# A change to a kernel

A Trainium2 kernel in raw Bass. Each change is traced through the code before it is run; then its result is given, and at the end why.

## The inputs

From the reference program:

~~~python
kernel_name = 'mk_seq_preln_d4_jaxref_r8_4e0b3b'
~~~

The reference program's inputs, by name, type and shape:

~~~text
L0_attn_x: float32 [16, 512, 128]
L0_attn_qkv_w: float32 [128, 384]
L0_attn_qkv_b: float32 [384]
L0_attn_out_w: float32 [128, 128]
L0_attn_out_b: float32 [128]
L0_attn_norm1_w: float32 [128]
L0_attn_norm2_w: float32 [128]
L0_attn_mlp_w1: float32 [128, 512]
L0_attn_mlp_b1: float32 [512]
L0_attn_mlp_w2: float32 [512, 128]
L0_attn_mlp_b2: float32 [128]
L0_ffn_W_r: float32 [128, 128]
L0_ffn_W_k: float32 [128, 128]
L0_ffn_W_v: float32 [128, 128]
L0_ffn_mu_r: float32 [128]
L0_ffn_mu_k: float32 [128]
L1_attn_Wq: float32 [128, 16, 64]
L1_attn_Wkv_down: float32 [128, 32]
L1_attn_Wk_up: float32 [32, 16, 64]
L1_attn_Wv_up: float32 [32, 16, 64]
L1_attn_Wout: float32 [16, 64, 128]
L1_ffn_router_w0: float32 [128, 32]
L1_ffn_wg0: float32 [32, 128, 64]
L1_ffn_wu0: float32 [32, 128, 64]
L1_ffn_wd0: float32 [32, 64, 128]
L1_ffn_router_w1: float32 [128, 32]
L1_ffn_wg1: float32 [32, 128, 64]
L1_ffn_wu1: float32 [32, 128, 64]
L1_ffn_wd1: float32 [32, 64, 128]
L2_attn_Wq: float32 [128, 128]
L2_attn_bq: float32 [128]
L2_attn_Wk: float32 [128, 128]
L2_attn_bk: float32 [128]
L2_attn_Wv: float32 [128, 128]
L2_attn_bv: float32 [128]
L2_attn_Wo: float32 [128, 128]
L2_attn_bo: float32 [128]
L2_ffn_router_w: float32 [8, 128]
L2_ffn_expert_weights: float32 [8, 128, 128]
L3_attn_norm_w: float32 [128]
L3_attn_in_proj_w: float32 [772, 128]
L3_attn_conv_w: float32 [512, 4]
L3_attn_conv_b: float32 [512]
L3_attn_dt_bias: float32 [4]
L3_attn_A_log: float32 [4]
L3_attn_D_param: float32 [4]
L3_attn_gate_w: float32 [256]
L3_attn_out_proj_w: float32 [128, 256]
L3_ffn_gamma1: float32 [128]
L3_ffn_Wq: float32 [128, 128]
L3_ffn_bq: float32 [128]
L3_ffn_Wdown: float32 [128, 64]
L3_ffn_bdown: float32 [64]
L3_ffn_Wup: float32 [64, 256]
L3_ffn_bup: float32 [256]
L3_ffn_Wo: float32 [128, 128]
L3_ffn_bo: float32 [128]
L3_ffn_gamma2: float32 [128]
L3_ffn_Wg: float32 [128, 8]
L3_ffn_bg: float32 [8]
L3_ffn_We: float32 [8, 128, 128]
~~~

## The kernel

This version passes the check below. Parts that the changes do not touch are left out, as marked.

~~~python
from contextlib import ExitStack
import numpy as np
import concourse.bass as bass
from concourse import mybir
ALU = mybir.AluOpType
ACT = mybir.ActivationFunctionType
AX = mybir.AxisListType.X
F32 = mybir.dt.float32
BF16 = mybir.dt.bfloat16
U32 = mybir.dt.uint32
SEQS, T, D = 16, 512, 128
TAPS = 4
PAD = TAPS - 1
P = 128
NT = T // P
PAIR = (0, 1)
H = 16
DH = D // H
# ... lines 19 to 21 left out
NE1, HID = 32, 64
NE2 = 8
# ... lines 24 to 28 left out
def program(nc, dram, x_in, out, scratch):
    with ExitStack() as ctx:
        def sb(name, shape, dt=F32):
            return ctx.enter_context(nc.sbuf_tensor(name, shape, dt))
# ... lines 33 to 35 left out
        W = {name: sb("w_" + name, list(dram[name].shape), dram[name].dtype)[:] for name in resident}
# ... lines 37 to 42 left out
        X = pair_sb("x", [P, NT, D])
# ... lines 44 to 54 left out
        NMAX = [sb(f"nmax{i}", [P, HG]) for i in range(4)]
# ... lines 56 to 64 left out
        bank = [ctx.enter_context(nc.psum_tensor(f"bank{i}", [P, 512], F32)) for i in range(8)]
        def pb(q, b):
            return bank[4 * q + b][:]
        def pb3(q, b, n=4):
            return bank[4 * q + b][:].rearrange("p (t d) -> p t d", t=n)
        at = 0
# ... lines 71 to 75 left out
        class Signals(dict):
            def __missing__(self, name):
                if len(self) == len(pool_of_signals):
                    pool_of_signals.append(ctx.enter_context(nc.semaphore(f"signal{len(self)}")))
# ... lines 80 to 148 left out
        mo_lg = [cut(q, 0, 8, NE1) for q in PAIR]
        mo_ex = [cut(q, 256, 8, NE1) for q in PAIR]
        mo_m8 = [cut(q, 512, 8, 8) for q in PAIR]
        mo_i8 = [cut(q, 576, 8, 8) for q in PAIR]
        mo_if = [cut(q, 640, 8, 8) for q in PAIR]
        mo_w = [cut(q, 704, 4, 8) for q in PAIR]
        mo_c = [cut(q, 736, 8, NE1) for q in PAIR]
        mo_t = [cut(q, 992, 8, NE1) for q in PAIR]
        mo_c3 = [cut(q, 1248, 8 * 48) for q in PAIR]
        mo_ct = [cut(q, 1632, 512) for q in PAIR]
# ... lines 159 to 178 left out
        ident, ident_b = W["ident"], W["ident_b"]
        sg = Signals()
# ... lines 181 to 184 left out
        with nc.Fori(0, SEQS // 2) as pair:
            for first, last in PARTS:
                sg = Signals()
                with nc.Block(no_gpsimd_drain=True) as block:
                    @block.sync
                    def _(sp):
                        for q in PAIR if first == 0 else ():
                            src = x_in[bass.ds(pair, 1), q].rearrange("b (t p) d -> p (b t) d", p=P)
                            sp.dma_start(X[q][:], src).then_inc(sg[f"x_loaded{q}"], 16)
# ... lines 194 to 218 left out
                        for q in PAIR if last == LAYERS else ():
                            dst = out[bass.ds(pair, 1), q].rearrange("b (t p) d -> p (b t) d", p=P)
                            sp.wait_ge(sg["layers_done"], q + 1)
                            sp.dma_start(dst, X[q][:]).then_inc(sg["x_stored"], 16)
# ... lines 223 to 245 left out
                                    pool.memset(at_stack[m // 2][row:row + 32], 0.0).then_inc(sg["l2_pads"], 1)
                                    pool.wait_ge(sg["l2_pads"], m + 1)
                    @block.vector
# ... lines 249 to 255 stand in the diff
                            dve.wait_ge(sg["dve_order"], chain[0])
                        def rstd():
                            norm[0] += 1
                            dve.wait_ge(sg["rstd_ready"], norm[0])
                        def layernorm_stats(q):
                            for t in range(NT):
                                i = dve.bn_stats(BS[q][:, t], X[q][:, t])
# ... lines 263 to 266 left out
                        def layernorm_apply(q, ready):
                            rstd()
                            for t in range(NT):
                                i = dve.tensor_scalar(A[q][:, t], X[q][:, t], MV[q][:, t, 0:1], RS[q][:, t:t + 1],
# ... lines 271 to 283 left out
                        def attention(tag):
                            def divide(c):
# ... lines 286 to 288 left out
                                dve.tensor_tensor(at_y[q][j], bank[6][:], F[q][:, PAD:],
                                                  ALU.mult).then_inc(sg[tag + "_y"], 1)
                            to_divide = None
                            for unit, block, used, ended in STEPS:
                                if unit is not None:
# ... lines 294 to 297 left out
                                    s = bank[k % 3][:, 0:P * (i + 1) * len(heads)]
# ... lines 299 to 301 left out
                                if block is not None and not on_act(block[0]):
# ... lines 303 to 306 left out
                                    dve.tensor_copy(PT[b % 3][:].rearrange("p t d -> p (t d)"),
                                                    bank[3 + b % 3][:]).then_inc(sg[tag + "_probt_dve"], 1)
                                if block is not None and block[1:] == (0, 0):
# ... lines 310 to 313 left out
                                    dve.reciprocal(at_rec, at_sum[:, c % 2]).then_inc(sg[tag + "_rec"], 1)
# ... lines 315 to 318 left out
                        def l0_attention():
# ... lines 320 to 327 left out
                            for q in PAIR:
                                dve.memset(l0_st[q][:, :, :, H * (DH + 1):], 0.0)
                                for half in range(2):
                                    dve.wait_ge(sg["l0_kv_mm"], 2 * q + half + 1)
                                    kv = pb3(q, 2 + half, 2)
                                    bias = W["l0_bkv"].unsqueeze(1)
# ... lines 334 to 349 left out
                            for q in PAIR:
                                for c in range(NT - 1):
                                    dve.wait_ge(sg["l0_state_mm"], (NT - 1) * q + c + 1)
                                    s_ps = pb(q, c)[:, 0:2 * H * (DH + 1)].rearrange("p (s c) -> p s c", s=2)
                                    bd = W["l0_diag"].unsqueeze(1).broadcast_to([P, 2, H * (DH + 1)])
# ... lines 355 to 361 left out
                            def divide(c):
                                q, j = divmod(c, HG)
                                dve.wait_ge(sg["l0_norm_mm"], c + 1)
                                dve.tensor_scalar(l0_rec, bank[7][:], 1e-6, None, ALU.add).then_inc(sg["l0_norm"], 1)
                                dve.wait_ge(sg["l0_norm"], c + 1)
                                done(dve.reciprocal(l0_rec, l0_rec))
                                dve.tensor_tensor(l0_y[q][j], l0_y[q][j], l0_rec, ALU.mult).then_inc(sg["l0_ctx"], 1)
                                dve.wait_ge(sg["l0_ctx"], c + 1)
                            for n in range(NT * QUARTETS):
# ... lines 371 to 373 left out
                                dve.tensor_tensor(PT[n % 3][:], bank[n % 3][:].rearrange("p (g t) -> p g t", g=HG),
                                                  W["l0_mask"].unsqueeze(1).broadcast_to([P, HG, P]),
# ... lines 376 to 379 left out
                            for q in PAIR:
                                done(dve.tensor_tensor(HR[q][:], A[q][:],
                                                       W["l0_bo"].unsqueeze(1).broadcast_to([P, NT, D]), ALU.add))
# ... lines 383 to 385 left out
                            for q in PAIR:
                                rms_apply(q, HR[q], B[q], "l0_b2")
                                done(dve.tensor_tensor(X[q][:], X[q][:], HR[q][:], ALU.add))
                                done(dve.tensor_tensor(X[q][:], X[q][:],
                                                       W["l0_b2"].unsqueeze(1).broadcast_to([P, NT, D]), ALU.add))
                            for q in PAIR:
                                dve.wait_ge(sg["l0_mlp_mm"], q + 1)
                                done(dve.tensor_tensor(X[q][:], X[q][:], pb3(q, 1), ALU.add))
                                layernorm_stats(q)
                        def l0_channel_mix():
# ... lines 396 to 408 left out
                            for q in PAIR:
# ... lines 410 to 412 left out
                                done(dve.scalar_tensor_tensor(X[q][:], B[q][:], 0.5, X[q][:], ALU.mult, ALU.add))
                                layernorm_stats(q)
                        def l1_attention():
# ... lines 416 to 423 left out
                            attention("l1")
                            for q in PAIR:
# ... lines 426 to 447 stand in the diff
                            return idx, w
                        def onehots(q, c, tmp, idx, w0, w1, n_e, g):
                            iota = W["iota"][:, 0:n_e].unsqueeze(1).broadcast_to([P, g, n_e])
                            dve.tensor_tensor(c, iota, idx[:, 0:g, 0:1].broadcast_to([P, g, n_e]), ALU.is_equal)
                            done(dve.tensor_tensor(tmp, iota, idx[:, 0:g, 1:2].broadcast_to([P, g, n_e]), ALU.is_equal))
                            dve.tensor_tensor(c, c, w0.unsqueeze(2).broadcast_to([P, g, n_e]), ALU.mult)
                            done(dve.tensor_tensor(tmp, tmp, w1.unsqueeze(2).broadcast_to([P, g, n_e]), ALU.mult))
                            done(dve.tensor_tensor(c, c, tmp, ALU.add))
                        def thirds(c, c3, ready):
                            done(dve.tensor_copy(c3[:, :, 0], c))
                            done(dve.tensor_tensor(c, c, c3[:, :, 0], ALU.subtract))
                            done(dve.tensor_copy(c3[:, :, 1], c))
                            done(dve.tensor_tensor(c, c, c3[:, :, 1], ALU.subtract))
                            dve.tensor_copy(c3[:, :, 2], c).then_inc(sg[ready], 1)
                        def l1_moe():
                            for q in PAIR:
                                layernorm_apply(q, "m_a")
# ... lines 465 to 477 stand in the diff
                                    dve.wait_ge(sg["m_silu"], k + 1)
                                    dve.wait_ge(sg["m_up"], k + 1)
                                    done(dve.tensor_tensor(mo_h[k % 3], mo_silu[k % 3], bank[2 + k % 2][:], ALU.mult))
                                    dve.wait_ge(sg["m_b"], k + 1)
                                    dve.tensor_tensor(mo_h[k % 3], mo_h[k % 3], bank[4 + k % 2][:],
                                                      ALU.mult).then_inc(sg["m_h"], 1)
                            for q in PAIR:
                                dve.wait_ge(sg["m_back_mm"], q + 1)
                                done(dve.tensor_tensor(X[q][:], X[q][:], pb3(q, 0), ALU.add))
                        def l2_attention():
# ... lines 488 to 491 left out
                            for q in PAIR:
                                for s, (bias, table) in enumerate((("l2_bk", "l2_rope_k"), ("l2_bq", "l2_rope_q"))):
                                    dve.wait_ge(sg["l2_qk_mm"], 2 * q + s + 1)
                                    done(dve.scalar_tensor_tensor(at_kq[q][s], pb(q, s), W[bias], W[table],
                                                                  ALU.add, ALU.mult))
                                    thirds(at_kq[q][s].unsqueeze(1), at_parts[q][:, s].unsqueeze(1), "l2_parts")
                                dve.wait_ge(sg["l2_v_mm"], q + 1)
                                dve.memset(at_va[q][:, :, D:], 0.0)
                                dve.tensor_tensor(at_va[q][:, :, 0:D], pb3(q, 2), W["l2_bv"].unsqueeze(1).broadcast_to(
                                    [P, NT, D]), ALU.add).then_inc(sg["l2_v"], 1)
                            attention("l2")
                            for q in PAIR:
                                done(dve.tensor_tensor(X[q][:], X[q][:],
                                                       W["l2_bo"].unsqueeze(1).broadcast_to([P, NT, D]), ALU.add))
                                dve.wait_ge(sg["l2_out_mm"], q + 1)
                                done(dve.tensor_tensor(X[q][:], X[q][:], pb3(q, 1), ALU.add))
                                layernorm_stats(q)
                        def gated_input(q, e, k, tag, used):
                            dve.wait_ge(sg[tag + "_weights"], k + 1)
                            if e >= 2:
                                dve.wait_ge(sg[tag + "_up"], used)
                            dve.tensor_tensor(mo_fb[q][:, e % 2], F[q][:, PAD:], pb(q, 1 + e % 2),
                                              ALU.mult).then_inc(sg[tag + "_fb"], 1)
# ... lines 515 to 549 stand in the diff
                                rms_stats(q, A[q][:], B[q][:])
                            for q in PAIR:
                                rms_apply(q, A[q], B[q], "l3_b")
                            for q in PAIR:
# ... lines 554 to 556 left out
                                done(dve.tensor_tensor(dtr, pb(q, 3)[:, 0:NT * NH3].rearrange("p (t h) -> p t h", t=NT),
                                                       W["l3_dtb"].unsqueeze(1).broadcast_to([P, NT, NH3]), ALU.add))
                                done(dve.tensor_scalar(neg, dtr, -1.0, None, ALU.mult))
                                dve.tensor_tensor(neg, neg, dtr, ALU.min).then_inc(sg["l3_absdt"], 1)
                            for q in PAIR:
# ... lines 562 to 565 left out
                                dve.tensor_tensor(da, dt, neg_a[:].unsqueeze(1).broadcast_to([P, NT, NH3]),
# ... lines 567 to 577 left out
                                for t in range(NT):
                                    xh = ma_xt[q][:, t].rearrange("p (h c) -> p h c", h=NH3)
                                    dve.tensor_tensor(ma_y[q][:, t], ma_xt[q][:, t], W["l3_d"], ALU.mult)
                                    dve.tensor_tensor(ma_xd[q][:, t].rearrange("p (h c) -> p h c", h=NH3), xh,
                                                      sm[:, 2, 4 * t:4 * t + 4].unsqueeze(2).broadcast_to([P, NH3, HP3]),
# ... lines 583 to 585 left out
                                for t in range(NT):
                                    i = dve.tensor_tensor(ma_xt[q][:, t].rearrange("p (h c) -> p h c", h=NH3),
                                                          ma_xd[q][:, t].rearrange("p (h c) -> p h c", h=NH3),
                                                          sm[:, 9, 4 * t:4 * t + 4].unsqueeze(2).broadcast_to([P, NH3, HP3]),
# ... lines 590 to 592 left out
                            for t in range(NT):
                                for q in PAIR:
# ... lines 595 to 597 left out
                                    dve.tensor_tensor(PT[q][:], PR[q][:].rearrange("p (h t) -> p h t", h=NH3),
                                                      pb(q, 1)[:, 0:P].unsqueeze(1).broadcast_to([P, NH3, P]),
                                                      ALU.mult).then_inc(sg["l3_w"], 1)
                                    if t > 0:
                                        ec = sm[:, 7, 4 * t:4 * t + 4].unsqueeze(2).broadcast_to([P, NH3, HP3])
# ... lines 603 to 610 left out
                                    if t < NT - 1:
# ... lines 612 to 616 left out
                                        else:
                                            et = sm[:, 8, 4 * t:4 * t + 4].unsqueeze(2).broadcast_to([P, NH3, HP3])
# ... lines 619 to 633 left out
                        def l3_ffn():
# ... lines 635 to 672 left out
                            def gate(q):
                                lg = mo_lg[q][:, 0:NT, 0:NE2]
# ... lines 675 to 681 left out
                            def gate_weights(q):
                                lg = mo_lg[q][:, 0:NT, 0:NE2]
# ... lines 684 to 703 left out
                            def experts(q, numbers):
                                for e in numbers:
                                    gated_input(q, e, NE2 * q + e, "f", NE2 * q + e - 1)
# ... lines 707 to 714 left out
                            for q in PAIR:
                                if q == 1:
                                    experts(1, range(NE2))
                                dve.wait_ge(sg["f_up"], NE2 * (q + 1))
                                dve.tensor_tensor(X[q][:], X[q][:], pb3(q, 3), ALU.add).then_inc(sg["layers_done"], 1)
# ... lines 720 to 723 left out
                    def _(act):
                        top = [0]
                        def to_f(q, wait, n, ready, scale=1.0, b=0):
                            act.wait_ge(sg[wait], n)
                            act.activation(F[q][:, PAD:], pb(q, b), ACT.Copy, scale=scale).then_inc(sg[ready], 1)
                        def attention(tag):
                            for unit, block, used, ended in STEPS:
                                if unit is not None:
# ... lines 732 to 739 left out
                                    for u, g in enumerate(heads):
                                        e = act.activation(at_pr[k % len(at_pr)][:, u * w:(u + 1) * w],
                                                           bank[k % 3][:, u * w:(u + 1) * w], ACT.Exp,
                                                           bias=NMAX[k % 4][:, u:u + 1],
                                                           accum_out=at_sum[:, c % 2, HG * i + g:HG * i + g + 1])
                                    e.then_inc(sg[tag + "_exp"], 1)
                                if block is not None and on_act(block[0]):
# ... lines 747 to 750 left out
                                    act.activation(PT[b % 3][:].rearrange("p t d -> p (t d)"), bank[3 + b % 3][:],
                                                   ACT.Copy).then_inc(sg[tag + "_probt_act"], 1)
                                if ended is not None:
# ... lines 754 to 756 left out
                                    act.activation(F[ended // HG][:, PAD:], bank[7][:], ACT.Copy
                                                   ).then_inc(sg[tag + "_rec_rows"], 1)
                        def top2_exp(q, ex, w):
                            top[0] += 1
                            act.wait_ge(sg["top_shift"], top[0])
                            act.activation(ex, ex, ACT.Exp)
                            act.activation(w, w, ACT.Exp).then_inc(sg["top_exp"], 1)
                        def l0_attention():
                            for q in PAIR:
                                to_f(q, "l0_turn", q + 1, "l0_f", W["l0_n1"][:, 0:1])
                            for q in PAIR:
                                act.wait_ge(sg["l0_k_mm"], q + 1)
                                act.activation(l0_k[q], pb(q, 0), ACT.Relu, bias=W["l0_bk"][:, 0:1]
                                               ).then_inc(sg["l0_k"], 1)
                                act.wait_ge(sg["l0_q_mm"], q + 1)
                                act.activation(l0_q[q], pb(q, 1), ACT.Relu, bias=W["l0_bq"][:, 0:1]
                                               ).then_inc(sg["l0_q"], 1)
                            for c in range(QUARTETS + 2):
                                if c >= 2:
                                    act.wait_ge(sg["l0_av"], NT * (c - 1))
                                    act.activation(l0_y[(c - 2) // HG][(c - 2) % HG], bank[5 + c % 2][:], ACT.Copy
                                                   ).then_inc(sg["l0_y"], 1)
                                if c < QUARTETS:
                                    q, j = divmod(c, HG)
                                    act.wait_ge(sg["l0_k"], q + 1)
                                    for g in range(HG):
                                        h = HG * g + j
                                        act.activation(l0_km[c % 2][g], l0_k[q], ACT.Copy,
# ... lines 785 to 787 left out
                            for q in PAIR:
                                for m in range(4):
                                    act.wait_ge(sg["l0_up_mm"], 4 * q + m + 1)
                                    act.activation(l0_gelu[q][:, m], pb(q, 2 + m % 2), ACT.Gelu_apprx_tanh,
                                                   bias=W["l0_b1"][:, m:m + 1]).then_inc(sg["l0_gelu"], 1)
# ... lines 793 to 801 left out
                        def l1_attention():
                            for q in PAIR:
                                to_f(q, "l1_turn", q + 1, "l1_f")
                            for q in PAIR:
                                for g in range(HG):
                                    act.wait_ge(sg["l1_q_mm"], q * HG + g + 1)
                                    act.activation(at_q[q][:, g], pb(q, g % 2), ACT.Copy,
                                                   scale=HD1 ** -0.5).then_inc(sg["l1_q"], 1)
                            attention("l1")
# ... lines 811 to 823 stand in the diff
                                    act.wait_ge(sg["m_gate"], k + 1)
# ... lines 825 to 830 stand in the diff
                        def l2_attention():
                            for q in PAIR:
                                to_f(q, "l2_turn", q + 1, "l2_f", b=3)
                            attention("l2")
                        def small_ct(q, tag):
                            act.wait_ge(sg[tag + "_ct_mm"], q + 1)
                            act.activation(mo_ct[q].bitcast(BF16)[0:24, 0:T], pb(q, 2).bitcast(BF16)[0:24, 0:T],
                                           ACT.Copy).then_inc(sg[tag + "_ct"], 1)
                        def l2_moe():
                            for q in PAIR:
# ... lines 841 to 847 stand in the diff
                                to_f(q, "l3_turn_b", q + 1, "l3_f", W["l3_nw"][:, 0:1])
                            for q in PAIR:
                                act.wait_ge(sg["l3_absdt"], q + 1)
                                act.activation(ma_sm[q][:, 10], ma_sm[q][:, 1], ACT.Exp).then_inc(sg["l3_expdt"], 1)
                            for q in PAIR:
                                act.wait_ge(sg["l3_expdt"], q + 1)
                                act.activation(ma_sm[q][:, 1], ma_sm[q][:, 10], ACT.Ln, bias=1.0).then_inc(sg["l3_ln"], 1)
                            for q in PAIR:
                                for c in range(4):
                                    act.wait_ge(sg["l3_xb_mm"], 4 * q + c + 1)
                                    act.activation(ma_xc[q][:, c], pb(q, c % 2), ACT.Silu,
                                                   bias=W["l3_cb"][:, c:c + 1]).then_inc(sg["l3_xc"], 1)
# ... lines 860 to 876 left out
                            for q in PAIR:
                                for c in range(2):
                                    act.wait_ge(sg["l3_yt_mm"], 2 * q + c + 1)
                                    act.activation(ma_xc[q][:, c], pb(q, c), ACT.Copy,
                                                   scale=W["l3_gw"][:, c:c + 1]).then_inc(sg["l3_yt"], 1)
                        def l3_ffn():
                            for q in PAIR:
                                to_f(q, "f_turn", q + 1, "f_f", W["l3f_g1"][:, 0:1])
                            for q in PAIR:
                                act.wait_ge(sg["f_down_mm"], q + 1)
                                act.activation(ht_dt[q][0:64], pb(q, 0)[0:64], ACT.Identity,
                                               bias=W["l3f_bd"][0:64, 0:1]).then_inc(sg["f_dt"], 1)
# ... lines 889 to 891 left out
                            for q in PAIR:
# ... lines 893 to 895 left out
                                act.activation(mo_lg[q][:, 0:NT, 0:NE2], mo_lg[q][:, 0:NT, 0:NE2],
# ... lines 897 to 902 left out
                    def _(pe):
# ... lines 904 to 908 left out
                        def tokens_by(q, b, w, width, at=0, k=P, last=True):
# ... lines 910 to 919 left out
                        def attention(tag, scores, values):
                            for unit, block, used, ended in STEPS:
# ... lines 922 to 935 left out
                                if block is not None:
# ... lines 937 to 941 left out
                                    for g in range(HG):
                                        k, u = unit_of(c, i, g)
                                        at = P * (u * (i + 1) + m)
# ... lines 945 to 971 left out
                        def l0_attention():
# ... lines 973 to 999 left out
                            for n in range(units + 3):
# ... lines 1001 to 1011 left out
                                if 2 <= n < units + 2:
# ... lines 1013 to 1020 left out
                                    for s in range(2 if c else 0):
                                        for g in range(HG):
                                            at = (DH + 1) * (HG * g + j)
                                            pe.matmul(out_of[g], l0_st[q][:, c - 1, s, at:at + 32], l0_qcs[q][:, s, tok],
                                                      start=False, stop=False, skip_group_check=True)
                                    for g in range(HG):
                                        at = (DH + 1) * (H * c + HG * g + j)
# ... lines 1028 to 1106 left out
                        def l1_moe():
                            for q in PAIR:
                                turn(q, A[q], "m_a", q + 1, "m_turn")
# ... lines 1110 to 1126 stand in the diff
                                            pe.wait_ge(sg["m_silu"], k - 1)
                                        pe.matmul(bank[k % 2][:], W["mo_wg"][:, n * P:(n + 1) * P], F[q][:, PAD:], start=True,
                                                  stop=True).then_inc(sg["m_gate"], 1)
                                        if k >= 2:
                                            pe.wait_ge(sg["m_h"], k - 1)
                                        pe.matmul(bank[2 + k % 2][:], W["mo_wu"][:, n * P:(n + 1) * P], F[q][:, PAD:],
                                                  start=True, stop=True).then_inc(sg["m_up"], 1)
                                        g, p = n // (NE1 // 2), n % (NE1 // 2)
                                        pe.matmul(bank[4 + k % 2][:], W["sel32"][:, p * P:(p + 1) * P],
                                                  mo_ct[q].bitcast(BF16)[0:96, g * T:(g + 1) * T], start=True,
                                                  stop=True).then_inc(sg["m_b"], 1)
                                    if n >= 2:
                                        k = q * NE1 + n - 2
                                        pe.wait_ge(sg["m_h"], k + 1)
                                        pe.matmul(bank[6 + q][:], W["mo_wd"][:, (n - 2) * P:(n - 1) * P], mo_h[k % 3],
                                                  start=(n == 2), stop=(n == NE1 + 1),
# ... lines 1143 to 1148 left out
                        def l2_attention():
# ... lines 1150 to 1167 left out
                            for q in PAIR:
                                pe.wait_ge(sg["l2_y"], 2 * HG)
                                for t in range(NT):
                                    for j in range(HG):
                                        i = pe.matmul(pb3(q, 1)[:, t], at_y[q][j][:, t * P:(t + 1) * P],
# ... lines 1173 to 1187 stand in the diff
                                                  stop=(e == NE2), skip_group_check=True)
                                i.then_inc(sg[tag + "_up"], 1)
                        def small_turn(q, tag):
                            pe.wait_ge(sg[tag + "_c3"], q + 1)
                            c3 = mo_c3[q][:, 0:NT * 12].bitcast(BF16).rearrange("p (g e) -> p g e", e=24)
                            for t in range(NT):
                                i = pe.transpose(pb(q, 2).bitcast(BF16)[0:24, t * P:(t + 1) * P], c3[:, t], ident_b)
                            i.then_inc(sg[tag + "_ct_mm"], 1)
                        def l2_moe():
                            for q in PAIR:
                                turn(q, A[q], "n_a", q + 1, "n_turn")
                            for q in PAIR:
                                pe.wait_ge(sg["n_f"], q + 1)
# ... lines 1201 to 1211 stand in the diff
                            for q in PAIR:
                                pe.wait_ge(sg["l3_f"], q + 1)
                                tokens_by(q, 3, W["l3_win"][:, 768:772], NH3).then_inc(sg["l3_dt_mm"], 1)
# ... lines 1215 to 1244 left out
                            for t in range(NT):
                                tok = slice(t * P, (t + 1) * P)
                                for q in PAIR:
# ... lines 1248 to 1256 left out
                                    pe.matmul(pb(q, 0), W["neg_tri"],
                                              sm[:, 3, NH3 * t:NH3 * (t + 1)].unsqueeze(2).broadcast_to([P, NH3, P]),
                                              start=False, stop=False, skip_group_check=True)
                                    pe.matmul(pb(q, 0), ident_b, W["mask_tb"].unsqueeze(1).broadcast_to([P, NH3, P]),
# ... lines 1261 to 1300 left out
                        def l3_ffn():
# ... lines 1302 to 1319 left out
                            def gate(q):
                                turn(q, B[q], "f_b2", q + 1, "f_turn3")
                                pe.wait_ge(sg["f_f3"], q + 1)
# ... lines 1323 to 1329 stand in the diff
                            output(1)
                            pe.wait_ge(sg["f_ct"], 1)
                            experts(0, (0, 1, 2))
                            gate(1)
                            experts(0, (3, 4, 5))
                            small_turn(1, "f")
                            experts(0, (6, 7, 8))
                            pe.wait_ge(sg["f_ct"], 2)
                            experts(1, range(NE2 + 1))
# ... lines 1339 to 1341 left out
                numbers = sorted(s.num for s in pool_of_signals)
                assert numbers == list(range(numbers[0], numbers[-1] + 1)), numbers
                nc.vector.sem_clear(range(numbers[0], numbers[-1] + 1))
# ... lines 1345 to 1350 left out
def unit_of(c, i, g):
    n, heads = next((n, heads) for n, (tile, heads) in enumerate(UNITS) if tile == i and g in heads)
    return len(UNITS) * c + n, heads.index(g)
def last_block(k):
    c, n = divmod(k, len(UNITS))
    return len(BLOCKS) * c + BLOCKS.index((UNITS[n][0], UNITS[n][0]))
# ... lines 1357 to 1367 left out
    ended = [u[0] // len(BLOCKS) if u and u[1:] == BLOCKS[-1] else None for u in used]
    return list(zip(made + [None] * AV_LAG, turned + [None] * AV_LAG, used, ended))
AV_LAG = 2
# ... lines 1371 to 1376 stand in the diff
def tables():
    f4 = np.float32
# ... lines 1379 to 1381 left out
    c = {"ident": np.eye(P, dtype=f4), "ident_b": np.eye(P).astype(bf)}
# ... lines 1383 to 1397 left out
    c["iota"] = np.broadcast_to(np.arange(NE1), (P, NE1)).astype(f4)
# ... lines 1399 to 1405 left out
    sel32 = np.zeros((3, NE1, NE1 // 2, P))
    for p in range(NE1 // 2):
# ... lines 1408 to 1410 left out
    sel8 = np.zeros((3, NE2, NE2, P))
    for e in range(NE2):
# ... lines 1413 to 1415 left out
def kernel(**inputs):
# ... lines 1417 to 1446 left out
    for s in "gu":
        a["mo_w" + s] = np.concatenate([g[f"L1_ffn_w{s}{i}"].transpose(1, 0, 2).reshape(D, -1) for i in range(2)], 1)
# ... lines 1449 to 1483 left out
~~~

## The check

Each version is built for the chip and then run in the instruction-level simulator with its race detector on. The run must end, and the outputs must be finite and agree with the reference within bounds. A version can fail by a data race, a semaphore race, a deadlock, NaN or inf, wrong values, a read of memory that it has not written, or a refusal by the build. The simulator fills memory that was never written with NaN and refuses most reads of bytes that still belong to an earlier tile. The race detector takes semaphore waits and drains, with what follows from them, as order. Queue order serves between TensorE's matmuls and transposes, except in the row-tile case below; on another engine it does not order a compute instruction's write after an earlier compute instruction's read, whatever the distance. It also counts as data races, when nothing orders them, two engines on one PSUM bank and 32-partition quadrant, reads included; two matmuls from different row tiles of one tiling mode into one bank and quadrant; and two Pool instructions in which different Q7 cores both read or both write the same 16 partitions, the cores being counted from each operand's start partition. A wait on an engine's compute instruction covers its earlier compute instructions. Most reads of SBUF or PSUM bytes last written under another tensor's name are refused, padding included.

## Change 1, to the kernel above

~~~diff
--- before.py
+++ after.py
@@ -249,7 +249,7 @@
                     def _(dve):
                         chain = [0]
                         norm = [0]
-                        counts = {}
+                        tops = [0]
                         def done(ins):
                             chain[0] += 1
                             ins.then_inc(sg["dve_order"], 1)
@@ -426,22 +426,23 @@
                                 dve.wait_ge(sg["l1_out_mm"], q + 1)
                                 done(dve.tensor_tensor(X[q][:], X[q][:], pb3(q, 2), ALU.add))
                                 layernorm_stats(q)
-                        def top2(q, lg, n_e, groups, renorm):
-                            m8, i8, idx, w = mo_m8[q], mo_i8[q].bitcast(U32), mo_if[q], mo_w[q]
+                        def top2(q, lg, groups):
+                            m8, i8 = mo_m8[q], mo_i8[q].bitcast(U32)
                             for r in range(groups):
                                 i = dve.max(m8[:, r], lg[:, r])
                             done(i)
                             for r in range(groups):
                                 i = dve.max_index(i8[:, r], m8[:, r], lg[:, r])
                             done(i)
-                            g = groups
+                        def top2_weights(q, lg, n_e, g):
+                            m8, i8, idx, w = mo_m8[q], mo_i8[q].bitcast(U32), mo_if[q], mo_w[q]
                             ex = mo_ex[q][:, 0:g, 0:n_e]
                             dve.tensor_tensor(ex, lg, m8[:, 0:g, 0:1].broadcast_to([P, g, n_e]), ALU.subtract)
                             dve.tensor_tensor(w[:, 3, 0:g], m8[:, 0:g, 1], m8[:, 0:g, 0],
                                               ALU.subtract).then_inc(sg["top_shift"], 1)
                             done(dve.tensor_copy(idx[:, 0:g], i8[:, 0:g]))
-                            counts["top"] = counts.get("top", 0) + 1
-                            dve.wait_ge(sg["top_exp"], counts["top"])
+                            tops[0] += 1
+                            dve.wait_ge(sg["top_exp"], tops[0])
                             done(dve.tensor_reduce(w[:, 0, 0:g], ex, AX, ALU.add))
                             done(dve.reciprocal(w[:, 0, 0:g], w[:, 0, 0:g]))
                             done(dve.tensor_tensor(w[:, 1, 0:g], w[:, 0, 0:g], w[:, 3, 0:g], ALU.mult))
@@ -465,13 +466,22 @@
                             for q in PAIR:
                                 dve.wait_ge(sg["m_logits_mm"], q + 1)
                                 done(dve.tensor_copy(mo_lg[q], pb(q, 1)[:, 0:8 * NE1].rearrange("p (g e) -> p g e", g=8)))
-                                idx, w = top2(q, mo_lg[q], NE1, 8, False)
+                            def find(q):
+                                top2(q, mo_lg[q], 8)
+                            def weigh(q):
+                                idx, w = top2_weights(q, mo_lg[q], NE1, 8)
                                 done(dve.tensor_scalar(w[:, 0:2], w[:, 0:2], 0.5, None, ALU.mult))
-                                onehots(q, mo_c[q], mo_t[q], idx, w[:, 0], w[:, 1], NE1, 8)
+                            def place(q):
+                                onehots(q, mo_c[q], mo_t[q], mo_if[q], mo_w[q][:, 0], mo_w[q][:, 1], NE1, 8)
                                 thirds(mo_c[q], mo_c3[q].bitcast(BF16).rearrange("p (g s e) -> p g s e", s=3, e=NE1),
                                        "m_c3")
+                            find(0)
+                            weigh(0)
+                            place(0)
                             for q in PAIR:
                                 for n in range(NE1):
+                                    if q == 0 and n in MOE_ROUTING:
+                                        (find, weigh, place)[MOE_ROUTING.index(n)](1)
                                     k = q * NE1 + n
                                     if k >= 3:
                                         dve.wait_ge(sg["m_down"], k - 2)
@@ -515,35 +525,51 @@
                         def l2_moe():
                             for q in PAIR:
                                 layernorm_apply(q, "n_a")
-                            for q in PAIR:
+                            def find(q):
                                 lg = mo_lg[q][:, 0:NT, 0:NE2]
                                 dve.wait_ge(sg["n_logits_mm"], q + 1)
                                 done(dve.tensor_copy(lg, pb(q, 1)[:, 0:NT * NE2].rearrange("p (t e) -> p t e", t=NT)))
-                                idx, w = top2(q, lg, NE2, NT, True)
-                                p0, p1, t2 = w[:, 0, 0:NT], w[:, 1, 0:NT], w[:, 2, 0:NT]
-                                t3 = w[:, 3, 0:NT]
-                                done(dve.tensor_tensor(t2, p0, p1, ALU.add))
-                                done(dve.tensor_scalar(t2, t2, 1e-6, None, ALU.add))
-                                done(dve.reciprocal(t2, t2))
-                                w0, w1 = w[:, 0, 4:8], w[:, 1, 4:8]
-                                dve.tensor_tensor(w0, p0, t2, ALU.mult)
-                                done(dve.tensor_tensor(w1, p1, t2, ALU.mult))
+                                top2(q, lg, NT)
+                            def weigh(q):
+                                idx, w = top2_weights(q, mo_lg[q][:, 0:NT, 0:NE2], NE2, NT)
+                                p0, p1, total, bias = (w[:, r, 0:NT] for r in range(4))
+                                w0, w1 = w[:, 0, NT:2 * NT], w[:, 1, NT:2 * NT]
+                                done(dve.tensor_tensor(total, p0, p1, ALU.add))
+                                done(dve.tensor_scalar(total, total, 1e-6, None, ALU.add))
+                                done(dve.reciprocal(total, total))
+                                dve.tensor_tensor(w0, p0, total, ALU.mult)
+                                done(dve.tensor_tensor(w1, p1, total, ALU.mult))
                                 dve.tensor_tensor(p0, p0, w0, ALU.mult)
                                 done(dve.tensor_tensor(p1, p1, w1, ALU.mult))
-                                done(dve.tensor_tensor(t3, p0, p1, ALU.add))
-                                done(dve.tensor_tensor(X[q][:], X[q][:], t3.unsqueeze(2).broadcast_to([P, NT, D]),
+                                done(dve.tensor_tensor(bias, p0, p1, ALU.add))
+                                done(dve.tensor_tensor(X[q][:], X[q][:], bias.unsqueeze(2).broadcast_to([P, NT, D]),
                                                        ALU.add))
-                                c = mo_c[q][:, 0:NT, 0:NE2]
-                                onehots(q, c, mo_t[q][:, 0:NT, 0:NE2], idx, w0, w1, NE2, NT)
+                            def place(q):
+                                c, w = mo_c[q][:, 0:NT, 0:NE2], mo_w[q]
+                                onehots(q, c, mo_t[q][:, 0:NT, 0:NE2], mo_if[q], w[:, 0, NT:2 * NT],
+                                        w[:, 1, NT:2 * NT], NE2, NT)
                                 thirds(c, mo_c3[q][:, 0:NT * 12].bitcast(BF16).rearrange("p (g s e) -> p g s e", s=3, e=NE2),
                                        "n_c3")
-                            for e in range(NE2):
-                                for q in PAIR:
-                                    gated_input(q, e, 2 * e + q, "n", 2 * (e - 2) + q + 1)
-                            for q in PAIR:
-                                dve.wait_ge(sg["n_up"], 2 * NE2 - 1 + q)
+                            def experts(q, numbers):
+                                for e in numbers:
+                                    gated_input(q, e, NE2 * q + e, "n", NE2 * q + e - 1)
+                            def add(q):
+                                dve.wait_ge(sg["n_up"], NE2 * (q + 1))
                                 done(dve.tensor_tensor(X[q][:], X[q][:], pb3(q, 3), ALU.add))
                                 layernorm_stats(q)
+                            find(0)
+                            weigh(0)
+                            place(0)
+                            find(1)
+                            experts(0, (0, 1))
+                            weigh(1)
+                            experts(0, (2, 3, 4))
+                            place(1)
+                            experts(0, (5, 6, 7))
+                            experts(1, (0, 1))
+                            add(0)
+                            experts(1, range(2, NE2))
+                            add(1)
                         def l3_mamba():
                             for q in PAIR:
                                 layernorm_apply(q, None)
@@ -811,13 +837,12 @@
                         def l1_moe():
                             for q in PAIR:
                                 to_f(q, "m_turn", q + 1, "m_f")
-                            for q in PAIR:
-                                top2_exp(q, mo_ex[q], mo_w[q][:, 3])
-                            for q in PAIR:
-                                for g in range(2):
-                                    act.wait_ge(sg["m_ct_mm"], 2 * q + g + 1)
-                                    act.activation(mo_ct[q].bitcast(BF16)[0:96, g * T:(g + 1) * T],
-                                                   pb(q, 2 + g).bitcast(BF16)[0:96, 0:T], ACT.Copy).then_inc(sg["m_ct"], 1)
+                            def combine_weights(q):
+                                act.wait_ge(sg["m_ct_mm"], q + 1)
+                                act.activation(mo_ct[q].bitcast(BF16)[0:96, :], bank[7][:].bitcast(BF16)[0:96, :],
+                                               ACT.Copy).then_inc(sg["m_ct"], 1)
+                            top2_exp(0, mo_ex[0], mo_w[0][:, 3])
+                            combine_weights(0)
                             for q in PAIR:
                                 for n in range(NE1):
                                     k = q * NE1 + n
@@ -825,6 +850,10 @@
                                     if k >= 3:
                                         act.wait_ge(sg["m_h"], k - 2)
                                     act.activation(mo_silu[k % 3], bank[k % 2][:], ACT.Silu).then_inc(sg["m_silu"], 1)
+                                    if k == MOE_ROUTING[1] - 1:
+                                        top2_exp(1, mo_ex[1], mo_w[1][:, 3])
+                                    if k == MOE_TURN:
+                                        combine_weights(1)
                             for q in PAIR:
                                 act.wait_ge(sg["m_down"], NE1 * (q + 1))
                                 act.activation(mo_acc[q], bank[6 + q][:], ACT.Copy).then_inc(sg["m_acc"], 1)
@@ -841,7 +870,6 @@
                                 to_f(q, "n_turn", q + 1, "n_f")
                             for q in PAIR:
                                 top2_exp(q, mo_ex[q][:, 0:NT, 0:NE2], mo_w[q][:, 3, 0:NT])
-                            for q in PAIR:
                                 small_ct(q, "n")
                         def l3_mamba():
                             for q in PAIR:
@@ -1110,17 +1138,20 @@
                             for q in PAIR:
                                 pe.wait_ge(sg["m_f"], q + 1)
                                 tokens_by(q, 1, W["mo_router"], 2 * NE1).then_inc(sg["m_logits_mm"], 1)
-                            for q in PAIR:
+                            def turn_weights(q):
                                 pe.wait_ge(sg["m_c3"], q + 1)
                                 c3 = mo_c3[q].bitcast(BF16).rearrange("p (g e) -> p g e", e=96)
                                 for g in range(2):
                                     for t in range(NT):
-                                        i = pe.transpose(pb(q, 2 + g).bitcast(BF16)[0:96, t * P:(t + 1) * P],
-                                                         c3[:, 2 * t + g], ident_b)
-                                    i.then_inc(sg["m_ct_mm"], 1)
-                            pe.wait_ge(sg["m_ct"], 4)
-                            for q in PAIR:
+                                        at = g * T + t * P
+                                        i = pe.transpose(bank[7][:].bitcast(BF16)[0:96, at:at + P], c3[:, 2 * t + g], ident_b)
+                                i.then_inc(sg["m_ct_mm"], 1)
+                            turn_weights(0)
+                            for q in PAIR:
+                                pe.wait_ge(sg["m_ct"], q + 1)
                                 for n in range(NE1 + 2):
+                                    if q == 0 and n == MOE_TURN:
+                                        turn_weights(1)
                                     if n < NE1:
                                         k = q * NE1 + n
                                         if k >= 2:
@@ -1173,15 +1204,15 @@
                                                       W["l2_wo4"][:, j], start=(j == 0), stop=(j == HG - 1),
                                                       skip_group_check=True)
                                 i.then_inc(sg["l2_out_mm"], 1)
-                        def expert_step(q, e, count, tag, weights):
+                        def expert_step(q, e, tag, weights):
                             if e < NE2:
                                 if e >= 2:
-                                    pe.wait_ge(sg[tag + "_fb"], count(e - 2))
+                                    pe.wait_ge(sg[tag + "_fb"], NE2 * q + e - 1)
                                 pe.matmul(pb(q, 1 + e % 2), W["sel8"][:, e * P:(e + 1) * P],
                                           mo_ct[q].bitcast(BF16)[0:24, 0:T], start=True,
                                           stop=True).then_inc(sg[tag + "_weights"], 1)
                             if e >= 1:
-                                pe.wait_ge(sg[tag + "_fb"], count(e - 1))
+                                pe.wait_ge(sg[tag + "_fb"], NE2 * q + e)
                                 for t in range(NT):
                                     i = pe.matmul(pb3(q, 3)[:, t], mo_fb[q][:, (e - 1) % 2, t * P:(t + 1) * P],
                                                   weights[:, (e - 1) * P:e * P], start=(e == 1 and t == 0),
@@ -1201,11 +1232,9 @@
                                 tokens_by(q, 1, W["l2f_router"], NE2).then_inc(sg["n_logits_mm"], 1)
                             for q in PAIR:
                                 small_turn(q, "n")
-                            for q in PAIR:
                                 pe.wait_ge(sg["n_ct"], q + 1)
-                            for e in range(NE2 + 1):
-                                for q in PAIR:
-                                    expert_step(q, e, lambda m: 2 * m + q + 1, "n", W["l2f_we"])
+                                for e in range(NE2 + 1):
+                                    expert_step(q, e, "n", W["l2f_we"])
                         def l3_mamba():
                             for q in PAIR:
                                 turn(q, B[q], "l3_b", q + 1, "l3_turn_b")
@@ -1323,7 +1352,7 @@
                                 tokens_by(q, 1, W["l3f_wg"], NE2).then_inc(sg["f_gate_mm"], 1)
                             def experts(q, steps):
                                 for e in steps:
-                                    expert_step(q, e, lambda m: NE2 * q + m + 1, "f", W["l3f_we"])
+                                    expert_step(q, e, "f", W["l3f_we"])
                             output(0)
                             gate(0)
                             small_turn(0, "f")
@@ -1371,6 +1400,8 @@
 STEPS = steps()
 PRODUCTS = (3, 2, 1)
 STACK_LOADS = sum(PRODUCTS) + len(PRODUCTS)
+MOE_ROUTING = (3, 6, 9)
+MOE_TURN = 14
 SETUP_ONLY = ("l3_cw", "l1_wq_t", "l1_wk_t", "l1_wv_t", "l1_wout")
 def on_act(b):
     return b % 10 in (2, 5, 8)
~~~

### Trace

1. Hunks in order.
 - Vector preamble: `counts = {}` becomes `tops = [0]`.
 - `top2` is split into `top2` (max, max_index) and `top2_weights` (mo_ex, mo_w, mo_if; `top_shift`, `top_exp`).
 - Vector l1_moe: both logits copies now come first. Routing of q=0 precedes the expert loop, and routing of q=1 sits inside it at n = 3, 6, 9.
 - Vector l2_moe: `find`/`weigh`/`place`/`experts`/`add`, with experts counted as NE2*q+e.
 - Scalar l1_moe: one copy of bank 7 per q into mo_ct, with q=1 moved into the silu loop.
 - Scalar l2_moe: `top2_exp(q)` then `small_ct(q)` for each q.
 - Tensor l1_moe: eight transposes into bank 7; `m_ct_mm` and `m_ct` now count one per q.
 - `expert_step`: `count` is dropped. Tensor l2_moe runs q by q. The l3_ffn call is adjusted.
 - Constants: `MOE_ROUTING = (3, 6, 9)`, `MOE_TURN = 14`.

2. Split top-2. The Vector side of `top_exp` counts `tops[0]`; the Scalar side counts `top[0]`. Both start at 0 in each block function and rise once per call, in the order q=0, q=1 per layer. `top_shift` rides on the write of w[:, 3], issued after the ex subtraction, so the wait covers both. The split leaves `done(i)` after max_index, so m8 and i8 are complete when `top2_weights` reads them. The index copy is followed by `done`, so `place` may read mo_if. No printed line still uses `counts` or the old signature. The l3 gating lines are left out, so their calls cannot be inspected.

3. l1 opening. Logits lie in banks 1 and 5 (`pb(q, 1)`), and both are copied with `done` before `find(0)`. `place(0)` raises m_c3 to 1 behind those copies, and the Tensor queue waits `m_c3` ≥ 1 before `turn_weights(0)`. So the later writes `bank[k % 2]` and `bank[4 + k % 2]` into banks 1 and 5 follow those reads. Banks 0 and 4 were read by `to_f`, and `m_f` ≥ 2 was waited for by the Tensor queue before. The l1 out-projection reads of banks 2 and 6 precede layernorm and the m_a chain.

4. Bank 7 shape. `at = g * T + t * P` runs 0, 128, ..., 896, and the last slice ends at 1024. A bank is 2 KiB, which is 1024 bf16. Every slice starts on a 4-byte boundary and has 128 elements, so the paired-word rule for narrow transposes in the Trainium skill's PSUM page puts each element at its own address. The copy reads `[0:96, :]`, 96 by 1024, all written. mo_ct is `cut(q, 1632, 512)`, also 1024 bf16. Expert matmuls read `[0:96, g * T:(g + 1) * T]`, matching the new layout g*T + t*P. Scalar may read PSUM in bf16 and writes SBUF here.

5. Is bank 7 in use elsewhere while it is turned? The down matmul writes `bank[6 + q]`: bank 6 for q=0 and bank 7 for q=1. Transposes for q=0 come before the loop; the Scalar copy raises m_ct to 1, awaited by `pe.wait_ge(sg["m_ct"], q + 1)`. Transposes for q=1 come at q=0, n=14, after that wait, so no read of bank 7 is pending. Before the first q=1 matmul the queue waits `m_ct` ≥ 2, so the second copy has finished. The q=1 group opens with `start=(n == 2)`, which overwrites. The attention layer's Scalar read of bank 7 lies behind l1_rec_rows and, through l1_y, the out matmuls and m_a, before this layer. No collision is found.

6. Can the interleaved loop lock up?
 - Trip 0: gate, up and b matmuls for k=0 issue; silu 0 and product 0 follow.
 - Before trip 3 Vector runs `find(1)`, which needs no other engine.
 - Before trip 6 it runs `weigh(1)` and waits `top_exp` ≥ 2. Scalar reaches `top2_exp(1)` after silu k=5, which needs m_gate 6 and m_h 3; Vector has already produced m_h 6. Vector raises `top_shift` before its wait. Neither side needs the other's later work.
 - Before trip 9 `place(1)` raises m_c3 to 2. Tensor needs that at n=14; Vector reaches trip 9 using only products for k ≤ 8, whose matmuls are already issued.
 - Scalar calls `combine_weights(1)` after silu k=14, whose gate matmul stands behind the transposes on the Tensor queue. So m_ct_mm = 2 does arrive.
 - At q=1, m_ct is 2, and the remaining trips to k=63 are as before.
 The cycle suspicion closes.

7. Do q=1 routing buffers survive the loop? mo_lg, mo_ex, mo_m8, mo_i8, mo_if, mo_w, mo_c, mo_t, mo_c3 and mo_ct occupy disjoint offsets 0 to 2144 of `cut(q, ...)`. These bytes, mo_ct's apart, were formerly finished before mo_h and mo_silu were written. The definitions of mo_h and mo_silu are left out, so an overlap with `cut(1, ...)` can be neither shown nor excluded; mo_ct, at the end of the same row, already had to live through the loop. For l2 the printed l3_ffn Tensor code interleaves `gate(1)` and `small_turn(1)` with `experts(0, ...)`, a similar overlap in lifetime of mo_fb[0] and routing data.

8. l2 Vector against Tensor. `expert_step` for q=0: e=0 writes bank 1 and e=1 writes bank 2. Bank 1 was read in `find(0)`, before n_c3=1, which `small_turn` awaits. Bank 2 was read by `small_ct(0)`, awaited through n_ct. At e=2 the wait is n_fb ≥ 1, product 0, the last reader of bank 1. At e ≥ 1 the wait is n_fb ≥ e, product e-1. Last trip, e=8: n_fb ≥ 8. For q=1, e=0 needs nothing, e=2 needs 9 and e=8 needs 16. Vector increments run 1..8 for q=0 and then 9..16, so one producer serves each threshold in order.

9. Slot reuse in mo_fb: gated_input e waits n_up ≥ NE2*q + e - 1. For q=0, e=2 that is 1, the matmul of expert 0, which read slot 0. For q=1, e=7 it is 14, expert 5, slot 1. Correct. `add(0)` waits 8, `add(1)` waits 16; those cover banks 3 and 7 completely.

10. l2 for a cycle through Scalar. Scalar runs top2_exp(0), small_ct(0), top2_exp(1), small_ct(1). Vector runs weigh(0), place(0), find(1), experts 0 and 1, weigh(1). Experts 0 and 1 need weights 1 and 2. The Tensor queue gives weight 1 after n_ct=1 and weight 2 at e=1 before it waits n_fb ≥ 1. Then weigh(1) raises top_shift, and Scalar, past small_ct(0), answers. Tensor stands at e=3 on n_fb ≥ 3 until experts 2 follows. place(1) precedes experts 5 to 7, so n_c3=2 is ready when Tensor ends q=0. experts(1, (0, 1)) then obtain weights 9 and 10. No cycle.

11. Bank 5 in l2: `find(1)` reads it after n_logits_mm=2, while Tensor works in banks 1 to 3. The q=1 write to bank 5 stands behind n_c3=2, later than that read. F[1] is read by Vector after n_logits_mm=2, whose matmuls waited on `n_f`. In `weigh`, w0 and w1 sit in columns 4 to 8, and no later write there precedes `place`.

12. l3: the dropped lambda gave NE2*q + m + 1; for m = e-2 and e-1 that is NE2*q+e-1 and NE2*q+e, identical. Layernorm statistics still come in the order q=0, q=1, before l3_mamba's two applies.

13. Weighing. Every printed handover has its wait. The riskiest new access is the reuse of bank 7 for q=1's transposes during q=0's expert loop; `pe.wait_ge(sg["m_ct"], q + 1)` closes it on both sides. The remaining doubt is the unprinted placement of mo_h and mo_silu. The forecast is that the version passes.

Verdict before the run: it passes the check (chance of passing: 87 in 100).

### Result

The version passed the check.

## Why change 1 passed

A near version failed with a data race:

~~~text
PsumBankConflict: PSUM bank conflict (core 0): DVE READ(bank5) and the earlier PE WRITE(bank5) both use PSUM bank 5, partitions 0-31, and nothing orders them: the earlier instruction is PE instruction #1705 and engine DVE is only synchronized with PE instructions through #1701.
Prior Instruction I-4658 :  PE Matmult out=[dt.float32@bank5_set:[[512, 128], [1, 512]]] in=[dt.bfloat16@arena0_set+3264:[[14336, 96], [1, 512]], dt.bfloat16@w_sel32_set+384:[[2048, 96], [1, 128]]] start_tensor_calc=True stop_tensor_calc=True tile_size=(128, 128) tile_position=(0, 0)  update:S[signal50]++1
[cut]
~~~

From that version to this one:

~~~diff
--- before.py
+++ after.py
@@ -464,7 +464,8 @@
                             for q in PAIR:
                                 layernorm_apply(q, "m_a")
-                            def find(q):
+                            for q in PAIR:
                                 dve.wait_ge(sg["m_logits_mm"], q + 1)
                                 done(dve.tensor_copy(mo_lg[q], pb(q, 1)[:, 0:8 * NE1].rearrange("p (g e) -> p g e", g=8)))
+                            def find(q):
                                 top2(q, mo_lg[q], 8)
                             def weigh(q):
~~~

The version could most easily have broken at bank 5. It holds the q=1 logits, `pb(1, 1)`, and is also the target of `bank[4 + k % 2]` for odd k. Here the loop `for q in PAIR:` copies both logits with `done(dve.tensor_copy(mo_lg[q], ...))` before `find(0)`. `place(0)` follows on Vector and raises `m_c3`. The Tensor queue waits for it in `turn_weights(0)`, ahead of every expert matmul, so the copy is finished before bank 5 is overwritten.

In the near version the copy sat inside `find`, so q=1's ran at n=3. The named write has `w_sel32_set+384`, which is p=3: the selector matmul for k=3, into bank 4+1=5. Vector had waited only for `m_b` of k=2. Four Tensor instructions on, past one down, one gate and one up matmul, comes k=3, which fits #1701 and #1705. The message does not print the reading instruction, but between Vector's wait for `m_b` of k=2 and its wait for `m_b` of k=3 the only Vector read of bank 5 in the code is the q=1 logits copy. The k=1 write was ordered ahead of that read and would already have destroyed the logits; that value error is not shown by a run.

The deciding rule is in the check and the message: two engines may not use one PSUM bank and quadrant unordered, reads included. The Trainium skill's PSUM page gives the same collision for the chip.

The trace in hindsight. The forecast was right. Step 3 decided it: both logits copies precede `find(0)`, and `m_c3` puts the matmuls into banks 1 and 5 behind them. Step 13 ranked bank 7 as riskiest, while the near version broke on bank 5. Step 2 left the l3 gating calls open, step 5 ordered the attention's bank 7 read through lines partly left out, and step 7 left the placement of mo_h and mo_silu open and leaned on an analogy for mo_fb. The simulator's pass settles these for this program; it does not settle them for the chip.

To carry over. When routing work is moved into a loop of matmuls, list which PSUM banks its inputs still occupy and which trip first writes them; copy those inputs out before a signal that the matmul queue waits on.
